# A change to a kernel

A Trainium2 kernel in raw Bass. Each change is traced through the code before it is run; then its result is given, and at the end why.

## The inputs

The reference program's inputs, by name, type and shape:

~~~text
L0_attn_a_x: float32 [32, 256, 128]
L0_attn_a_Wq: float32 [128, 128]
L0_attn_a_Wk: float32 [128, 128]
L0_attn_a_Wq2: float32 [128, 128]
L0_attn_a_Wk2: float32 [128, 128]
L0_attn_a_Wv: float32 [128, 128]
L0_attn_a_Wproj: float32 [128, 128]
L0_attn_b_W_charge: float32 [1, 128]
L0_attn_b_b_charge: float32 [1]
L0_attn_b_W_shell: float32 [64, 128]
L0_attn_b_b_shell: float32 [64]
L0_attn_b_omega: float32 [32, 64]
L0_attn_b_rff_bias: float32 [32]
L0_attn_b_W_combine: float32 [64, 320]
L0_attn_b_W_v: float32 [128, 128]
L0_attn_b_b_v: float32 [128]
L0_attn_b_W_out: float32 [128, 128]
L0_attn_b_b_out: float32 [128]
L0_attn_b_log_temp: float32 []
L0_ffn_centroids: float32 [8, 128]
L0_ffn_ln_g: float32 [128]
L0_ffn_ln_b: float32 [128]
L0_ffn_w1: float32 [8, 128, 512]
L0_ffn_b1: float32 [8, 512]
L0_ffn_w2: float32 [8, 512, 128]
L0_ffn_b2: float32 [8, 128]
~~~

## The kernel

This version passes the check below. Parts that the changes do not touch are left out, as marked.

~~~python
import math
from contextlib import ExitStack
import concourse.bass as bass
from concourse import mybir
F32 = mybir.dt.float32
BF16 = mybir.dt.bfloat16
I32 = mybir.dt.int32
U32 = mybir.dt.uint32
ALU = mybir.AluOpType
ACT = mybir.ActivationFunctionType
AX = mybir.AxisListType
P = 128
D = 128
B, T = 32, 256
TOKENS = B * T
TILES = TOKENS // P
PER = T // P
H = 16
DH = D // H
E = 8
CAP = TOKENS // E
F = 512
FC = F // P
SLOTS = CAP // P
# ... lines 25 to 28 left out
GROUP = 4
PASSES = 8
CANDS = 15
TAKEN = -1.5e38
ROUND = 1.5 * 2.0**23
TWO_PI = (6.28125, 0.0019350051879882812, 3.0199159819567e-07)
PI = 3.1415925
ROOM = 1
def wait_apart(eng, semaphore, value, passed):
    eng.wait_ge(semaphore, value)
    eng.sem_inc(passed, 1)
class Chain:
    def __init__(self, eng, sem):
        self.eng, self.sem, self.n = eng, sem, 0
# ... lines 43 to 48 left out
    def sem(name):
        used.append(nc.alloc_semaphore(name))
        return used[-1]
# ... lines 52 to 66 left out
        norm_rows = nc.dram_tensor("norm_rows", (TOKENS, D), F32, kind="Internal").ap()
        ffn_rows = nc.dram_tensor("ffn_rows", (TOKENS, D), F32, kind="Internal").ap()
# ... lines 69 to 99 left out
def statistics(nc, sem, k, tag, twice=False):
    with ExitStack() as ctx:
        def sb(name, shape, dt=F32):
            return ctx.enter_context(nc.sbuf_tensor(f"{name}_{tag}", shape, dt))
# ... lines 104 to 145 left out
        def sb(name, shape, dt=F32):
            return ctx.enter_context(nc.sbuf_tensor(f"{name}_aa", shape, dt))
        def ps(name):
            return ctx.enter_context(nc.psum_tensor(f"{name}_aa", [P, 512], F32))
# ... lines 150 to 188 left out
        passed = sem("aa_passed")
# ... lines 190 to 214 left out
                def turn(g, par, i, more):
                    if more:
                        queries(g + 1, 1 - par)
# ... lines 218 to 232 left out
                def turn(g, par, i, more):
                    for h in range(H):
                        wait_apart(pool, patt_done, H * g + h + 1, passed)
                        diag = patt[h % 4][:, :].rearrange("p (c q) -> p c q", q=P)[:, 0:3:2, :]
                        pool.affine_select(out=diag, in_=diag, pattern=[[0, 2], [1, P]], compare_op=ALU.is_ge,
                                           fill=0.0, base=0, channel_multiplier=-1).then_inc(masked, 1)
                        if more and h == 8:
                            keys(g + 1, 1 - par)
                        if more and h == 12:
                            queries(g + 1, 1 - par, (spread[par], 256 * i + 256))
# ... lines 243 to 390 left out
def normalise_for_experts(nc, sem, d, k, norm_rows, layer):
# ... lines 392 to 394 left out
    with ExitStack() as ctx:
        def sb(name, shape, dt=F32):
            return ctx.enter_context(nc.sbuf_tensor(f"{name}_{tag}", shape, dt))
        def ps(name):
            return ctx.enter_context(nc.psum_tensor(f"{name}_{tag}", [P, 512], F32))
        k = {**k, "rstd_1": sb("rstd_1", [P, TILES]), "rstd_2": sb("rstd_2", [P, TILES]), "shift_2": sb("shift_2", [P, TILES])}
        statistics(nc, sem, k, tag, twice=True)
        gain = sb("gain", [P, D])
        bias = sb("bias", [P, D])
# ... lines 404 to 408 left out
        p_t = [ps(f"p_t{i}") for i in range(2)]
# ... lines 410 to 420 left out
        rows = norm_rows.rearrange("(n p) d -> p n d", p=P)
# ... lines 422 to 425 left out
        with nc.Block() as block:
            @block.sync
            def _(sp):
# ... lines 429 to 434 left out
                sp.dma_start(bias[:], d["L0_ffn_ln_b"].rearrange("(a d) -> a d", a=1).broadcast_to([P, D])).then_inc(loaded, 16)
                sp.dma_start(cent[:], d["centroids_t"]).then_inc(loaded, 16)
                def turn(g, b, i):
                    sp.wait_ge(norm_done, g + 3)
                    sp.dma_start(rows[:, bass.ds(GROUP * g, GROUP), :], norm[b][:]).then_inc(stored[b], 16)
                plan(sp, turn)
                for counter in stored:
                    sp.wait_ge(counter, ROOM + 16 * (steps // NB))
            @block.vector
            def _(dve):
                dve.wait_ge(loaded, 48)
                def turn(g, b, i):
                    dve.wait_ge(gained_done, g + 1)
                    for j in range(GROUP):
                        n = GROUP * g + j
                        dve.tensor_scalar(raw[b % 2][:, j, :], k["x"][:, n, :], k["rstd_2"][:, bass.ds(n, 1)],
                                          k["shift_2"][:, bass.ds(n, 1)], ALU.mult, ALU.add).then_inc(raw_done, 1)
                    dve.wait_ge(raw_done, GROUP * g + GROUP)
                    dve.wait_ge(norm_done, g + 1)
                    dve.tensor_tensor(gained[b % 2][:], raw[b % 2][:], gain[:, None, :].broadcast_to([P, GROUP, D]),
                                      ALU.mult).then_inc(gained_done, 1)
                plan(dve, turn)
                dve.wait_ge(scored, steps + 2)
                dve.tensor_copy(k["scores"][:, :, :], p_sc[:, :].rearrange("p (n e) -> p e n", e=E)).then_inc(kept, 1)
            @block.gpsimd
            def _(pool):
                pool.wait_ge(loaded, 48)
                def turn(g, b, i):
                    pool.wait_ge(gained_done, g + 3)
                    pool.wait_ge(stored[b], ROOM + 16 * i)
                    pool.wait_ge(turned, g + 1)
                    pool.tensor_tensor(norm[b][:], gained[b % 2][:], bias[:, None, :].broadcast_to([P, GROUP, D]),
                                       ALU.add).then_inc(norm_done, 1)
                plan(pool, turn)
            @block.tensor
            def _(pe):
                pe.wait_ge(loaded, 48)
                def turn(g, b, i):
                    pe.wait_ge(norm_done, g + 3)
                    pe.wait_ge(copied, g + 1)
                    for j in range(GROUP):
                        mm = pe.transpose(p_t[b % 2][:, j * P:(j + 1) * P], norm[b][:, j, :], k["ident"][:])
                    mm.then_inc(turned, 1)
                    pe.wait_ge(copied, g + 3)
                    for j in range(GROUP):
                        mm = pe.matmul(p_sc[:, bass.ds((GROUP * g + j) * E, E)], norm_t[b % 2][:, j, :], cent[:],
                                       start=True, stop=True)
                    mm.then_inc(scored, 1)
                plan(pe, turn)
            @block.scalar
            def _(act):
                def turn(g, b, i):
                    act.wait_ge(raw_done, GROUP * g + GROUP)
                    for j in range(GROUP):
                        n = GROUP * g + j
                        act.activation(k["x"][:, n, :], k["x"][:, n, :], ACT.Identity, bias=k["shift"][:, bass.ds(n, 1)],
                                       scale=k["rstd_1"][:, bass.ds(n, 1)]).then_inc(x_done, 1)
                    act.wait_ge(turned, g + NB + 1)
                    act.wait_ge(scored, g + 1)
                    act.activation(norm_t[b % 2][:], p_t[b % 2][:, :].rearrange("p (j q) -> p j q", j=GROUP),
                                   ACT.Identity).then_inc(copied, 1)
# ... lines 496 to 501 stand in the diff
        def ps(name):
            return ctx.enter_context(nc.psum_tensor(f"{name}_{tag}", [P, 512], F32))
        first_cand = sb("first_cand", [P, CANDS])
        digits = sb("digits", [P, PASSES, CANDS], U32)
        weight = sb("weight", [P, PASSES])
        before = sb("before", [P, P], BF16)
        ones = sb("ones", [P, P], BF16)
        lanes = sb("lanes", [P, P], BF16)
        place = sb("place", [P, TILES, 2, SLOTS], BF16)
        eighth = sb("eighth", [P, 2, SLOTS], BF16)
        ones_f = sb("ones_f", [P, TILES])
        avail = sb("avail", [P, TILES])
        s = sb("s", [P, TILES])
        cand = sb("cand", [P, CANDS], U32)
# ... lines 516 to 539 stand in the diff
        w1 = [sb(f"w1_{i}", [P, F]) for i in range(2)]
        w2 = [sb(f"w2_{i}", [P, FC, D]) for i in range(2)]
        b1 = [sb(f"b1_{i}", [P, FC]) for i in range(2)]
        b2 = [sb(f"b2_{i}", [P, D]) for i in range(2)]
        rows = [sb(f"rows{i}", [P, SLOTS, D]) for i in range(2)]
        rows_t = sb("rows_t", [P, CAP])
        hid = sb("hid", [P, FC, CAP])
# ... lines 547 to 566 stand in the diff
        rt_done = sem(f"rows_turned_{tag}")
        rt_copied = sem(f"rows_t_copied_{tag}")
        up_done = sem(f"up_done_{tag}")
        gelu_done = sem(f"gelu_done_{tag}")
        down_done = sem(f"down_done_{tag}")
        y_copied = sem(f"y_copied_{tag}")
        y_ready = sem(f"y_ready_{tag}")
        scattered = [sem(f"scattered{i}_{tag}") for i in range(2)]
# ... lines 575 to 605 stand in the diff
                    sp.dma_start(b2[par][:], b2_src).then_inc(wl[par], 16)
                plan(sp, turn)
            @block.vector
            def _(dve):
                dve.wait_ge(consts, 16 * 7)
                dve.memset(ones[:], 1.0).then_inc(sv, 1)
# ... lines 612 to 775 stand in the diff
                    for m in range(8):
                        gelu(m)
                    copy_y(0)
                    copy_y(1)
# ... lines 780 to 808 stand in the diff
    per = TILES // steps
    with ExitStack() as ctx:
        buf = [ctx.enter_context(nc.sbuf_tensor(f"buf{i}_{tag}", [P, per, D], F32)) for i in range(4)]
        loaded = [sem(f"rows_loaded{i}_{tag}") for i in range(4)]
        added = sem(f"rows_added_{tag}")
        measured = sem(f"rows_measured_{tag}")
        stored = sem(f"out_stored_{tag}")
        rows = rows_dram.rearrange("(n p) d -> p n d", p=P)
        out_v = out.rearrange("b (t p) d -> p (b t) d", p=P) if out is not None else None
        with nc.Block() as block:
            @block.sync
            def _(sp):
                for g in range(steps):
                    if g >= 4:
                        sp.wait_ge(added, g - 3)
                    sp.dma_start(buf[g % 4][:], rows[:, g * per:(g + 1) * per, :]).then_inc(loaded[g % 4], 16)
            if out is not None:
                @block.scalar
                def _(act):
                    for g in range(steps):
                        act.wait_ge(added, g + 1)
                        act.dma_start(out_v[:, g * per:(g + 1) * per, :], k["x"][:, g * per:(g + 1) * per, :]).then_inc(stored, 16)
                    act.wait_ge(stored, 16 * steps)
            @block.vector
            def _(dve):
                for g in range(steps):
                    dve.wait_ge(loaded[g % 4], 16 * (g // 4) + 16)
                    part = k["x"][:, g * per:(g + 1) * per, :]
                    dve.tensor_tensor(part, part, buf[g % 4][:], ALU.add).then_inc(added, 1)
                    if out is None:
                        dve.wait_ge(added, g + 1)
                        for n in range(g * per, (g + 1) * per):
# ... lines 841 to 851 left out
def features(nc, d, k, sem, values, phases, powers, decay):
    W = FEAT + D
    steps = TILES // GROUP
    with ExitStack() as ctx:
        def sb(name, shape, dt=F32):
            return ctx.enter_context(nc.sbuf_tensor(f"{name}_fe", shape, dt))
        def ps(name):
            return ctx.enter_context(nc.psum_tensor(f"{name}_fe", [P, 512], F32))
# ... lines 860 to 878 left out
        p_t = [ps(f"p_t{i}") for i in range(2)]
# ... lines 880 to 1004 left out
def attend(nc, d, k, sem, values, phases, powers, decay):
    KC = 3
    with ExitStack() as ctx:
        def sb(name, shape, dt=F32):
            return ctx.enter_context(nc.sbuf_tensor(f"{name}_at", shape, dt))
        def ps(name):
            return ctx.enter_context(nc.psum_tensor(f"{name}_at", [P, 512], F32))
# ... lines 1012 to 1033 left out
        p_y = ps("p_y")
# ... lines 1035 to 1054 left out
        passed = sem("at_passed")
# ... lines 1056 to 1060 left out
        with nc.Block() as block:
# ... lines 1062 to 1090 left out
            def _(pe):
# ... lines 1092 to 1094 left out
                def turn(g, par):
# ... lines 1096 to 1115 left out
                    for c in range(3):
                        mm = pe.transpose(p_pt[:, c * P:(c + 1) * P], prob[par][:, c * P:(c + 1) * P], k["ident"][:])
# ... lines 1118 to 1125 left out
                    for t in range(PER):
                        mm = pe.matmul(p_y[:, t * D:(t + 1) * D], o_t[par][:, t * P:(t + 1) * P], w_out[:], start=True, stop=True)
# ... lines 1128 to 1147 left out
            def _(dve):
                def turn(g, par):
# ... lines 1150 to 1152 left out
                    dve.tensor_tensor_reduce(logit[par][:, P:384], p_s[par][:, P:384], decay[:], 1.0, -3.0e38,
                                             ALU.mult, ALU.max, top[par][:, 1:2]).then_inc(l_done, 1)
                    dve.wait_ge(l_done, ROOM + 2 * g + 2)
                    dve.tensor_scalar(ntop[par][:], top[par][:], -1.0, None, ALU.mult).then_inc(n_done, 1)
# ... lines 1157 to 1163 left out
                    for t in range(PER):
                        tile = bass.ds(PER * g + t, 1)
                        xs = k["x"][:, tile, :].rearrange("p a e -> p (a e)")
                        dve.scalar_tensor_tensor(xs, p_y[:, t * D:(t + 1) * D], rmass[par][:, t:t + 1], xs,
                                                 ALU.mult, ALU.add).then_inc(x_done, 1)
                    for t in range(PER):
                        dve.wait_ge(x_done, ROOM + 2 * g + t + 1)
                        tile = bass.ds(PER * g + t, 1)
# ... lines 1172 to 1174 left out
def _layouts(i):
    import numpy as np
    def rope_pair(w):
        t = np.asarray(w).T
        half = np.arange(D).reshape(H, 2, DH // 2)[:, ::-1, :].reshape(D)
        return np.stack([t, t[:, half]], 0)
# ... lines 1181 to 1199 left out
def _constants():
    import numpy as np
    bfloat16 = mybir.dt.np(BF16)
    c = {"c_ident": np.eye(P, dtype=np.float32)}
    inv = 1.0 / 10000.0 ** (np.arange(0, DH, 2, dtype=np.float32) / np.float32(DH))
    freqs = np.outer(np.arange(T, dtype=np.float32), inv.astype(np.float32)).astype(np.float32)
    cos, sin = np.cos(freqs).astype(np.float32).T, np.sin(freqs).astype(np.float32).T
    c["c_rope"] = np.stack([np.tile(np.concatenate([cos, cos]), (H, 1)),
                            np.tile(np.concatenate([sin, -sin]), (H, 1))], 1)
    keys = (np.arange(1, CANDS + 1, dtype=np.uint64) << 28).astype(np.uint32)
    bits = np.where(keys >> 31, keys ^ np.uint32(1 << 31), ~keys)
    c["c_first_cand"] = np.tile(bits.view(np.float32), (P, 1))
    shifts = 28 - 4 * np.arange(PASSES)
    dig = np.stack([(np.arange(1, CANDS + 1, dtype=np.uint64) << int(s)).astype(np.uint32) for s in shifts])
# ... lines 1214 to 1220 stand in the diff
    place[:, :, 1, :] = p[:, None, None]
    c["c_place"] = place.astype(bfloat16)
    c["c_eighth"] = np.tile(np.arange(SLOTS).astype(bfloat16), (P, 2, 1))
    q, m = np.arange(P)[:, None], np.arange(T)[None, :]
    c["c_decay"] = np.exp(np.float32(-0.3) * np.abs(q + P - m).astype(np.float32) / np.float32(10.0)).astype(np.float32)
    c["c_bar"] = np.where(p[:, None] < p[None, :], -1e30, 0.0).astype(bfloat16)
    c["c_ident_b"] = np.eye(P).astype(bfloat16)
    scale = math.sqrt(2.0 / (2 * RFF)) * math.sqrt(math.exp(-0.5))
# ... lines 1229 to 1249 left out
~~~

## The check

Each version is built for the chip and then run in the instruction-level simulator with its race detector on. The run must end, and the outputs must be finite and agree with the reference within bounds. A version can fail by a data race, a semaphore race, a deadlock, NaN or inf, wrong values, a read of memory that it has not written, or a refusal by the build. The simulator fills memory that was never written with NaN and refuses most reads of bytes that still belong to an earlier tile.

## Change 1, to the kernel above

~~~diff
--- before.py
+++ after.py
@@ -496,6 +496,8 @@
                 plan(act, turn)
 def experts(nc, sem, d, k, norm_rows, ffn_rows, layer):
     tag = f"e{layer}"
+    CHUNKS = 8
+    per = TILES // CHUNKS
     with ExitStack() as ctx:
         def sb(name, shape, dt=F32):
             return ctx.enter_context(nc.sbuf_tensor(f"{name}_{tag}", shape, dt))
@@ -516,24 +518,27 @@
         reach = sb("reach", [P, TILES, CANDS], BF16)
         count = sb("count", [P, CANDS])
         passed = sb("passed", [P, CANDS])
-        found_f = sb("found_f", [P, 1])
         found = sb("found", [P, 1], U32)
         prefix = sb("prefix", [P, 1], U32)
         flip = sb("flip", [P, 1], U32)
         above = sb("above", [P, TILES], BF16)
         equal = sb("equal", [P, TILES], BF16)
         total = sb("total", [P, TILES])
+        sure = sb("sure", [P, 1])
         need = sb("need", [P, 1])
         rank = sb("rank", [P, TILES])
         within = sb("within", [P, TILES])
-        chosen = sb("chosen", [P, TILES], BF16)
+        chosen = [sb(f"chosen{i}", [P, TILES], BF16) for i in range(2)]
+        upto = sb("upto", [P, TILES])
+        order = sb("order", [P, TILES])
         slot = sb("slot", [P, TILES])
         slot_i = sb("slot_i", [P, TILES], I32)
         low = sb("low", [P, TILES], I32)
         high = sb("high", [P, TILES], I32)
-        low_f = sb("low_f", [P, TILES])
-        high_f = sb("high_f", [P, TILES])
+        low_b = sb("low_b", [P, TILES], BF16)
+        high_b = sb("high_b", [P, TILES], BF16)
         lane_of = sb("lane_of", [P, TILES, P], BF16)
+        tile_is = sb("tile_is", [P, TILES, 2 * SLOTS], BF16)
         tile_of = sb("tile_of", [P, TILES, 2, SLOTS], BF16)
         tok_hi = sb("tok_hi", [P, SLOTS])
         index = [sb(f"index{i}", [P, SLOTS], U32) for i in range(2)]
@@ -547,20 +552,26 @@
         y = sb("y", [P, SLOTS, D])
         yb = [sb(f"yb{i}", [P, SLOTS, D]) for i in range(2)]
         p_cnt = ps("p_cnt")
-        p_pre = ps("p_pre")
-        p_tot = ps("p_tot")
-        p_idx = ps("p_idx")
+        p_rank = ps("p_rank")
+        p_list = ps("p_list")
         p_t = ps("p_t")
         p_h = [ps(f"p_h{i}") for i in range(2)]
-        p_y = ps("p_y")
+        p_y = [ps(f"p_y{i}") for i in range(2)]
+        p_idx = p_list[:, 2 * TILES:2 * TILES + 2 * SLOTS]
         consts = sem(f"consts_{tag}")
         wl = [sem(f"expert_loaded{i}_{tag}") for i in range(2)]
         reached = sem(f"reached_{tag}")
         counted = sem(f"counted_{tag}")
         sv = sem(f"search_step_{tag}")
+        lv = sem(f"list_step_{tag}")
+        prefixed = sem(f"prefixed_{tag}")
         marked = sem(f"marked_{tag}")
         ranked = sem(f"ranked_{tag}")
-        onehot = sem(f"onehot_{tag}")
+        chosen_done = sem(f"chosen_{tag}")
+        chosen_ranked = sem(f"chosen_ranked_{tag}")
+        slots_done = sem(f"slots_done_{tag}")
+        lanes_done = sem(f"lanes_done_{tag}")
+        tiles_done = sem(f"tiles_done_{tag}")
         listed = sem(f"listed_{tag}")
         index_done = sem(f"index_done_{tag}")
         gathered = [sem(f"gathered{i}_{tag}") for i in range(2)]
@@ -575,31 +586,38 @@
         scatters_seen = sem(f"scatters_seen_{tag}")
         wait_passed = sem(f"passed_{tag}")
         def plan(eng, turn):
-            turn(0, 0, 0, search=True, compute=False)
-            with eng.Fori(0, (E - 2) // 2) as i:
-                turn(2 * i + 1, 1, i, search=True, compute=True)
-                turn(2 * i + 2, 0, i + 1, search=True, compute=True)
-            turn(E - 1, 1, E // 2 - 1, search=False, compute=True)
-            turn(E, 0, E // 2, search=None, compute=True)
-        LINKS = 1 + 6 * PASSES + 2 - 1 + 1 + 6 + 14
+            for e in range(3):
+                turn(e, e % 2, e // 2)
+            with eng.Fori(0, (E - 4) // 2) as i:
+                turn(2 * i + 3, 1, i + 1)
+                turn(2 * i + 4, 0, i + 2)
+            for e in range(E - 1, E + 2):
+                turn(e, e % 2, e // 2)
+        def does(e):
+            if not isinstance(e, int):
+                return True, (e - 1,), True
+            lists = () if e == 0 or e > E - 1 else (e - 1,) if e < E - 1 else (e - 1, e)
+            return e < E - 1, lists, e >= 2
+        MARK_LINKS = 1 + 4 * PASSES + 3 + 1
+        SEARCH_LINKS = MARK_LINKS + 6
+        PREFIXES = PASSES - 2
+        LIST_LINKS = 8
         with nc.Block() as block:
             @block.sync
             def _(sp):
-                for counter in (y_ready, scatters_seen, rt_copied, y_copied, up_done, down_done, rt_done):
-                    sp.sem_inc(counter, ROOM)
                 for dst, src in ((first_cand, "c_first_cand"), (digits, "c_digits"), (weight, "c_weight"),
                                  (before, "c_before"), (lanes, "c_lanes"), (place, "c_place"), (eighth, "c_eighth")):
                     sp.dma_start(dst[:], d[src]).then_inc(consts, 16)
-                def turn(e, par, i, search, compute):
-                    if search is None:
+                def turn(e, par, half):
+                    if isinstance(e, int) and e >= E:
                         return
                     at = bass.ds(e, 1) if not isinstance(e, int) else slice(e, e + 1)
                     w1_src = d["L0_ffn_w1"][at, :, :].rearrange("a p f -> (a p) f")
                     w2_src = d["L0_ffn_w2"][at, :, :].rearrange("a (p c) n -> (a p) c n", c=FC)
                     b1_src = d["L0_ffn_b1"][at, :].rearrange("a (p c) -> (a p) c", c=FC)
                     b2_src = d["L0_ffn_b2"][at, :].broadcast_to([P, D])
-                    if not isinstance(e, int) or e > 0:
-                        sp.wait_ge(y_ready, ROOM + e - 1)
+                    if not isinstance(e, int) or e > 1:
+                        sp.wait_ge(y_ready, e - 1)
                     sp.dma_start(w1[par][:], w1_src).then_inc(wl[par], 16)
                     sp.dma_start(w2[par][:], w2_src).then_inc(wl[par], 16)
                     sp.dma_start(b1[par][:], b1_src).then_inc(wl[par], 16)
@@ -612,164 +630,221 @@
                 dve.memset(ones_f[:], 1.0).then_inc(sv, 1)
                 dve.memset(avail[:], -TAKEN).then_inc(sv, 1)
                 dve.wait_ge(sv, 3)
-                def turn(e, par, i, search, compute):
-                    if search is None:
-                        return
-                    base = 3 + LINKS * e
+                def listing(l, par):
+                    done = [0]
+                    def link(ins):
+                        done[0] += 1
+                        ins.then_inc(lv, 1)
+                        dve.wait_ge(lv, LIST_LINKS * l + done[0])
+                    def slots():
+                        dve.wait_ge(chosen_ranked, l + 1)
+                        link(dve.tensor_tensor_scan(upto[:], ones_f[:], p_list[:, TILES:2 * TILES], 0.0, ALU.mult, ALU.add))
+                        link(dve.tensor_tensor(order[:], upto[:], p_list[:, 0:TILES], ALU.add))
+                        link(dve.scalar_tensor_tensor(slot[:], order[:], 1.0, chosen[par][:], ALU.add, ALU.mult))
+                    def parts():
+                        link(dve.tensor_scalar(slot_i[:], slot[:], -1.0, None, ALU.add))
+                        dve.tensor_scalar(low[:], slot_i[:], P - 1, None, ALU.bitwise_and).then_inc(lv, 1)
+                        done[0] += 1
+                        link(dve.tensor_scalar(high[:], slot_i[:], 7, None, ALU.arith_shift_right))
+                    def narrow():
+                        dve.tensor_copy(low_b[:], low[:]).then_inc(lv, 1)
+                        done[0] += 1
+                        link(dve.tensor_copy(high_b[:], high[:]))
+                        if not isinstance(l, int) or l > 0:
+                            dve.wait_ge(tiles_done, l)
+                        dve.tensor_tensor(tile_is[:], high_b[:, :, None].broadcast_to([P, TILES, 2 * SLOTS]),
+                                          eighth[:].rearrange("p a b -> p (a b)")[:, None, :].broadcast_to([P, TILES, 2 * SLOTS]),
+                                          ALU.is_equal).then_inc(slots_done, 1)
+                    def lane_chunk(c):
+                        if c == 0 and (not isinstance(l, int) or l > 0):
+                            dve.wait_ge(listed, l)
+                        part = slice(c * per, (c + 1) * per)
+                        dve.tensor_tensor(lane_of[:, part, :], low_b[:, part, None].broadcast_to([P, per, P]),
+                                          lanes[:, None, :].broadcast_to([P, per, P]), ALU.is_equal).then_inc(lanes_done, 1)
+                    def result():
+                        dve.wait_ge(listed, l + 1)
+                        if not isinstance(l, int) or l > 1:
+                            dve.wait_ge(scatters_seen, l - 1)
+                        dve.tensor_scalar(tok_hi[:], p_idx[:, 0:SLOTS], float(P), None, ALU.mult).then_inc(index_done, 1)
+                        dve.wait_ge(index_done, 2 * l + 1)
+                        dve.tensor_tensor(index[par][:], tok_hi[:], p_idx[:, SLOTS:2 * SLOTS], ALU.add).then_inc(index_done, 1)
+                        assert done[0] == LIST_LINKS, done
+                    return slots, parts, narrow, lane_chunk, result
+                def turn(e, par, half):
+                    seek, lists, _ = does(e)
                     done = [0]
                     def link(ins):
                         done[0] += 1
                         ins.then_inc(sv, 1)
-                        dve.wait_ge(sv, base + done[0])
+                        dve.wait_ge(sv, 3 + SEARCH_LINKS * e + done[0])
+                    if isinstance(e, int) and e >= E:
+                        return
                     at = bass.ds(e, 1) if not isinstance(e, int) else slice(e, e + 1)
-                    if search:
-                        link(dve.tensor_tensor(s[:], k["scores"][:, at, :].rearrange("p a n -> p (a n)"), avail[:], ALU.min))
-                        for n in range(PASSES):
-                            c = (first_cand[:] if n == 0 else cand[:].bitcast(F32))[:, None, :].broadcast_to([P, TILES, CANDS])
-                            dve.tensor_tensor(reach[:], s[:, :, None].broadcast_to([P, TILES, CANDS]), c,
-                                              ALU.is_ge).then_inc(reached, 1)
-                            dve.wait_ge(counted, PASSES * e + n + 1)
-                            link(dve.tensor_reduce(count[:], p_cnt[:, 0:8 * CANDS].rearrange("p (n c) -> p c n", c=CANDS), AX.X, ALU.add))
-                            link(dve.tensor_scalar(passed[:], count[:], float(CAP), weight[:, n:n + 1], ALU.is_ge, ALU.mult))
-                            link(dve.tensor_reduce(found_f[:], passed[:], AX.X, ALU.add))
-                            link(dve.tensor_copy(found[:], found_f[:]))
-                            if n == 0:
-                                link(dve.tensor_scalar(flip[:].bitcast(I32), found[:].bitcast(I32), -1, 31, ALU.bitwise_xor, ALU.arith_shift_right))
-                                link(dve.tensor_scalar(flip[:].bitcast(I32), flip[:].bitcast(I32), -2**31, None, ALU.bitwise_or))
-                                link(dve.tensor_tensor(prefix[:], found[:], flip[:], ALU.bitwise_xor))
-                            else:
-                                link(dve.tensor_tensor(prefix[:], prefix[:], found[:], ALU.bitwise_xor))
-                            if n + 1 < PASSES:
-                                link(dve.tensor_scalar(cand[:], digits[:, n + 1, :], prefix[:, 0:1], None, ALU.bitwise_xor))
-                        limit = prefix[:].bitcast(F32)
-                        link(dve.tensor_scalar(above[:], s[:], limit, None, ALU.is_gt))
-                        dve.tensor_scalar(equal[:], s[:], limit, None, ALU.is_equal).then_inc(marked, 1)
-                        dve.wait_ge(ranked, 2 * e + 1)
-                        link(dve.tensor_reduce(need[:], p_idx[:, 0:TILES], AX.X, ALU.add))
-                        link(dve.tensor_scalar(need[:], need[:], -1.0, float(CAP), ALU.mult, ALU.add))
-                        link(dve.tensor_tensor_scan(total[:], ones_f[:], p_tot[:, 0:TILES], 0.0, ALU.mult, ALU.add))
-                        link(dve.tensor_tensor(rank[:], total[:], p_tot[:, 0:TILES], ALU.subtract))
-                        link(dve.tensor_tensor(rank[:], rank[:], p_pre[:, 0:TILES], ALU.add))
-                        link(dve.scalar_tensor_tensor(within[:], rank[:], need[:, 0:1], equal[:], ALU.is_lt, ALU.mult))
-                        dve.tensor_tensor(chosen[:], within[:], above[:], ALU.add).then_inc(marked, 1)
-                    else:
-                        dve.tensor_scalar(chosen[:], avail[:], 0.0, None, ALU.is_gt).then_inc(marked, 1)
-                    dve.wait_ge(ranked, 2 * e + 2 if search else 2 * E - 1)
-                    link(dve.tensor_tensor_scan(total[:], ones_f[:], p_tot[:, 0:TILES], 0.0, ALU.mult, ALU.add))
-                    link(dve.tensor_tensor(rank[:], total[:], p_tot[:, 0:TILES], ALU.subtract))
-                    link(dve.tensor_tensor(rank[:], rank[:], p_pre[:, 0:TILES], ALU.add))
-                    link(dve.scalar_tensor_tensor(slot[:], rank[:], 1.0, chosen[:], ALU.add, ALU.mult))
-                    link(dve.tensor_scalar(slot_i[:], slot[:], -1.0, None, ALU.add))
-                    link(dve.tensor_scalar(low[:], slot_i[:], P - 1, None, ALU.bitwise_and))
-                    link(dve.tensor_scalar(high[:], slot_i[:], 7, None, ALU.arith_shift_right))
-                    link(dve.tensor_copy(low_f[:], low[:]))
-                    link(dve.tensor_copy(high_f[:], high[:]))
-                    link(dve.tensor_tensor(lane_of[:], low_f[:, :, None].broadcast_to([P, TILES, P]),
-                                           lanes[:, None, :].broadcast_to([P, TILES, P]), ALU.is_equal))
-                    link(dve.tensor_tensor(tile_of[:].rearrange("p n a b -> p n (a b)"), high_f[:, :, None].broadcast_to([P, TILES, 2 * SLOTS]),
-                                           eighth[:].rearrange("p a b -> p (a b)")[:, None, :].broadcast_to([P, TILES, 2 * SLOTS]), ALU.is_equal))
-                    dve.tensor_tensor(tile_of[:], tile_of[:], place[:], ALU.mult).then_inc(onehot, 1)
-                    link(dve.tensor_scalar(slot[:], chosen[:], 2 * TAKEN, -TAKEN, ALU.mult, ALU.add))
-                    link(dve.tensor_tensor(avail[:], avail[:], slot[:], ALU.min))
-                    dve.wait_ge(listed, e + 1)
-                    if not isinstance(e, int) or e > 0:
-                        dve.wait_ge(scatters_seen, ROOM + e - 1)
-                    link(dve.tensor_scalar(tok_hi[:], p_idx[:, 0:SLOTS], float(P), None, ALU.mult))
-                    dve.tensor_tensor(index[par][:], tok_hi[:], p_idx[:, SLOTS:2 * SLOTS], ALU.add).then_inc(index_done, 1)
-                    assert not search or done[0] == LINKS, done
+                    if not seek:
+                        dve.tensor_scalar(chosen[par][:], avail[:], 0.0, None, ALU.is_gt).then_inc(chosen_done, 1)
+                        for l in lists:
+                            slots, parts, narrow, lane_chunk, result = listing(l, l % 2)
+                            slots(), parts(), narrow()
+                            for c in range(CHUNKS):
+                                lane_chunk(c)
+                            result()
+                        return
+                    windows = [[] for _ in range(PASSES)]
+                    if lists:
+                        slots, parts, narrow, lane_chunk, result = listing(lists[0], 1 - par)
+                        chunks = [lambda c=c: lane_chunk(c) for c in range(CHUNKS)]
+                        windows = [[slots], [parts, narrow], chunks[0:2], chunks[2:4], chunks[4:6], chunks[6:8], [], [result]]
+                    link(dve.tensor_tensor(s[:], k["scores"][:, at, :].rearrange("p a n -> p (a n)"), avail[:], ALU.min))
+                    for n in range(PASSES):
+                        c = (first_cand[:] if n == 0 else cand[:].bitcast(F32))[:, None, :].broadcast_to([P, TILES, CANDS])
+                        dve.tensor_tensor(reach[:], s[:, :, None].broadcast_to([P, TILES, CANDS]), c,
+                                          ALU.is_ge).then_inc(reached, 1)
+                        for piece in windows[n]:
+                            piece()
+                        dve.wait_ge(counted, PASSES * e + n + 1)
+                        link(dve.tensor_reduce(count[:], p_cnt[:, 0:8 * CANDS].rearrange("p (n c) -> p c n", c=CANDS), AX.X, ALU.add))
+                        link(dve.tensor_scalar(passed[:], count[:], float(CAP), weight[:, n:n + 1], ALU.is_ge, ALU.mult))
+                        with nc.allow_low_precision(reason="a digit times its weight is exact in both"):
+                            link(dve.tensor_reduce(found[:], passed[:], AX.X, ALU.add))
+                        if n == 0:
+                            link(dve.tensor_scalar(flip[:].bitcast(I32), found[:].bitcast(I32), -1, 31, ALU.bitwise_xor, ALU.arith_shift_right))
+                            link(dve.tensor_scalar(flip[:].bitcast(I32), flip[:].bitcast(I32), -2**31, None, ALU.bitwise_or))
+                            link(dve.tensor_tensor(prefix[:], found[:], flip[:], ALU.bitwise_xor))
+                            link(dve.tensor_scalar(cand[:], digits[:, 1, :], prefix[:, 0:1], None, ALU.bitwise_xor))
+                        elif n + 1 < PASSES:
+                            link(dve.tensor_scalar(cand[:], digits[:, n + 1, :], prefix[:, 0:1], found[:, 0:1],
+                                                   ALU.bitwise_xor, ALU.bitwise_xor))
+                            dve.tensor_tensor(prefix[:], prefix[:], found[:], ALU.bitwise_xor).then_inc(prefixed, 1)
+                            dve.wait_ge(prefixed, PREFIXES * e + n)
+                        else:
+                            link(dve.tensor_tensor(prefix[:], prefix[:], found[:], ALU.bitwise_xor))
+                    limit = prefix[:].bitcast(F32)
+                    dve.tensor_scalar(equal[:], s[:], limit, None, ALU.is_equal).then_inc(marked, 1)
+                    link(dve.tensor_scalar(above[:], s[:], limit, None, ALU.is_gt))
+                    dve.wait_ge(ranked, e + 1)
+                    link(dve.tensor_reduce(sure[:], p_rank[:, 2 * TILES:3 * TILES], AX.X, ALU.add))
+                    link(dve.tensor_scalar(need[:], sure[:], -1.0, float(CAP), ALU.mult, ALU.add))
+                    link(dve.tensor_tensor_scan(total[:], ones_f[:], p_rank[:, TILES:2 * TILES], 0.0, ALU.mult, ALU.add))
+                    link(dve.tensor_tensor(rank[:], total[:], p_rank[:, 0:TILES], ALU.add))
+                    link(dve.scalar_tensor_tensor(within[:], rank[:], need[:, 0:1], equal[:], ALU.is_lt, ALU.mult))
+                    dve.tensor_tensor(chosen[par][:], within[:], above[:], ALU.add).then_inc(chosen_done, 1)
+                    dve.wait_ge(chosen_done, e + 1)
+                    link(dve.scalar_tensor_tensor(avail[:], chosen[par][:], 2 * TAKEN, avail[:], ALU.mult, ALU.add))
+                    assert done[0] == SEARCH_LINKS, done
                 plan(dve, turn)
             @block.tensor
             def _(pe):
                 pe.wait_ge(consts, 16 * 7)
                 pe.wait_ge(sv, 3)
-                def turn(e, par, i, search, compute):
-                    o = 1 - par
-                    oi = i if par == 1 else i - 1
-                    c = e - 1
-                    def turn_rows(half):
-                        if half == 0:
-                            pe.wait_ge(gathered[o], 16 * SLOTS * (oi + 1))
-                            pe.wait_ge(wl[o], 64 * (oi + 1))
-                        pe.wait_ge(rt_copied, ROOM + 2 * c + half)
+                def turn(e, par, half):
+                    seek, lists, compute = does(e)
+                    c = e - 2
+                    def turn_rows(h):
+                        if h == 0:
+                            pe.wait_ge(gathered[par], 16 * SLOTS * half)
+                            pe.wait_ge(wl[par], 64 * half)
+                        if not isinstance(e, int) or c > 0 or h > 0:
+                            pe.wait_ge(rt_copied, 2 * c + h)
                         for j in range(4):
-                            mm = pe.transpose(p_t[:, j * P:(j + 1) * P], rows[o][:, 4 * half + j, :], k["ident"][:])
+                            mm = pe.transpose(p_t[:, j * P:(j + 1) * P], rows[par][:, 4 * h + j, :], k["ident"][:])
                         mm.then_inc(rt_done, 1)
                     def up(m):
-                        f, half = m % FC, m // FC
-                        pe.wait_ge(rt_copied, ROOM + 2 * c + half + 1)
+                        f, h = m % FC, m // FC
+                        pe.wait_ge(rt_copied, 2 * c + h + 1)
                         if m >= 2:
                             pe.wait_ge(gelu_done, 8 * c + m - 1)
-                        pe.matmul(p_h[m % 2][:], w1[o][:, f:F:FC], rows_t[:, half * 512:(half + 1) * 512],
+                        pe.matmul(p_h[m % 2][:], w1[par][:, f:F:FC], rows_t[:, h * 512:(h + 1) * 512],
                                   start=True, stop=True).then_inc(up_done, 1)
                     def down(t):
                         pe.wait_ge(gelu_done, 8 * c + (4 if t < 4 else 8))
-                        if t % 4 == 0:
-                            pe.wait_ge(y_copied, ROOM + 2 * c + t // 4)
+                        if t % 4 == 0 and (not isinstance(e, int) or c > 0):
+                            pe.wait_ge(y_copied, 2 * c - 1 + t // 4)
                         for f in range(FC):
-                            mm = pe.matmul(p_y[:, (t % 4) * D:(t % 4 + 1) * D], hid[:, f, t * P:(t + 1) * P], w2[o][:, f, :],
+                            mm = pe.matmul(p_y[t // 4][:, (t % 4) * D:(t % 4 + 1) * D], hid[:, f, t * P:(t + 1) * P], w2[par][:, f, :],
                                            start=(f == 0), stop=(f == FC - 1))
                         if t % 4 == 3:
                             mm.then_inc(down_done, 1)
-                    def ranks(marks, value):
-                        pe.wait_ge(marked, value)
-                        pe.matmul(p_pre[:, 0:TILES], before[:], marks[:], start=True, stop=True)
-                        return pe.matmul(p_tot[:, 0:TILES], ones[:], marks[:], start=True, stop=True)
-                    def choose():
-                        if search:
-                            ranks(equal, 2 * e + 1)
-                            pe.matmul(p_idx[:, 0:TILES], ones[:], above[:], start=True, stop=True).then_inc(ranked, 1)
-                            ranks(chosen, 2 * e + 2).then_inc(ranked, 1)
-                        else:
-                            ranks(chosen, 2 * E - 1).then_inc(ranked, 1)
-                        pe.wait_ge(onehot, e + 1)
-                        for n in range(TILES):
-                            mm = pe.matmul(p_idx[:, 0:2 * SLOTS], lane_of[:, n, :], tile_of[:, n, :, :].rearrange("p a b -> p (a b)"),
-                                           start=(n == 0), stop=(n == TILES - 1))
-                        mm.then_inc(listed, 1)
-                    pieces = [[], [lambda: turn_rows(0)], [lambda: turn_rows(1), lambda: up(0), lambda: up(1)],
-                              [lambda: up(2), lambda: up(3)], [lambda: up(4), lambda: up(5)],
-                              [lambda: up(6), lambda: up(7), lambda: down(0)],
-                              [lambda: down(1), lambda: down(2), lambda: down(3)],
-                              [lambda: down(4), lambda: down(5), lambda: down(6), lambda: down(7)]]
-                    if search is False:
-                        choose()
+                    def list_chunk(l, n):
+                        pe.wait_ge(lanes_done, CHUNKS * l + n + 1)
+                        if n == 0:
+                            pe.wait_ge(tiles_done, l + 1)
+                        for t in range(n * per, (n + 1) * per):
+                            mm = pe.matmul(p_idx, lane_of[:, t, :], tile_of[:, t, :, :].rearrange("p a b -> p (a b)"),
+                                           start=(t == 0), stop=(t == TILES - 1))
+                        if n == CHUNKS - 1:
+                            mm.then_inc(listed, 1)
+                    def rank_chosen(l, lpar):
+                        pe.wait_ge(chosen_done, l + 1)
+                        if not isinstance(l, int) or l > 0:
+                            pe.wait_ge(index_done, 2 * l)
+                        pe.matmul(p_list[:, 0:TILES], before[:], chosen[lpar][:], start=True, stop=True)
+                        pe.matmul(p_list[:, TILES:2 * TILES], ones[:], chosen[lpar][:], start=True, stop=True).then_inc(chosen_ranked, 1)
+                    pieces = [[] for _ in range(PASSES + 2)]
+                    if compute:
+                        pieces = [[lambda: turn_rows(0)], [lambda: turn_rows(1), lambda: up(0)],
+                                  [lambda: up(1), lambda: up(2)], [lambda: up(3), lambda: up(4)],
+                                  [lambda: up(5), lambda: up(6)], [lambda: up(7), lambda: down(0)],
+                                  [lambda: down(1), lambda: down(2)], [lambda: down(3), lambda: down(4)],
+                                  [lambda: down(5)], [lambda: down(6), lambda: down(7)]]
+                    if not seek:
+                        for l in lists:
+                            if l == E - 1:
+                                rank_chosen(l, l % 2)
+                            for n in range(CHUNKS):
+                                list_chunk(l, n)
+                        for piece in sum(pieces, []):
+                            piece()
+                        return
+                    if lists:
+                        l = lists[0]
+                        for n in range(2, 6):
+                            pieces[n + 1] = [lambda n=n: list_chunk(l, 2 * n - 4), lambda n=n: list_chunk(l, 2 * n - 3)] + pieces[n + 1]
                     for n in range(PASSES):
-                        if search:
-                            pe.wait_ge(reached, PASSES * e + n + 1)
-                            for q in range(8):
-                                mm = pe.matmul(p_cnt[:, 0:8 * CANDS], ones[:],
-                                               reach[:, q * 8:(q + 1) * 8, :].rearrange("p n c -> p (n c)"),
-                                               start=(q == 0), stop=(q == 7))
-                            mm.then_inc(counted, 1)
-                        if compute:
-                            for piece in pieces[n]:
-                                piece()
-                    if search:
-                        choose()
+                        pe.wait_ge(reached, PASSES * e + n + 1)
+                        for q in range(8):
+                            mm = pe.matmul(p_cnt[:, 0:8 * CANDS], ones[:],
+                                           reach[:, q * 8:(q + 1) * 8, :].rearrange("p n c -> p (n c)"),
+                                           start=(q == 0), stop=(q == 7))
+                        mm.then_inc(counted, 1)
+                        for piece in pieces[n]:
+                            piece()
+                    pe.wait_ge(marked, e + 1)
+                    pe.matmul(p_rank[:, 0:TILES], before[:], equal[:], start=True, stop=True)
+                    pe.matmul(p_rank[:, TILES:2 * TILES], ones[:], equal[:], start=True, stop=True)
+                    pe.wait_ge(sv, 3 + SEARCH_LINKS * e + MARK_LINKS)
+                    pe.matmul(p_rank[:, 2 * TILES:3 * TILES], ones[:], above[:], start=True, stop=True).then_inc(ranked, 1)
+                    for piece in pieces[PASSES]:
+                        piece()
+                    rank_chosen(e, par)
+                    for piece in pieces[PASSES + 1]:
+                        piece()
                 plan(pe, turn)
             @block.scalar
             def _(act):
-                def turn(e, par, i, search, compute):
+                def turn(e, par, half):
+                    _, _, compute = does(e)
                     if not compute:
                         return
-                    o = 1 - par
-                    oi = i if par == 1 else i - 1
-                    c = e - 1
-                    def copy_rows(half):
-                        act.wait_ge(rt_done, ROOM + 2 * c + half + 1)
-                        act.wait_ge(up_done, ROOM + 8 * c)
-                        act.activation(rows_t[:, half * 512:(half + 1) * 512], p_t[:], ACT.Identity).then_inc(rt_copied, 1)
+                    c = e - 2
+                    later = not isinstance(e, int) or c > 0
+                    def copy_rows(h):
+                        act.wait_ge(rt_done, 2 * c + h + 1)
+                        if later:
+                            act.wait_ge(up_done, 8 * c)
+                        act.activation(rows_t[:, h * 512:(h + 1) * 512], p_t[:], ACT.Identity).then_inc(rt_copied, 1)
                     def gelu(m):
-                        f, half = m % FC, m // FC
-                        act.wait_ge(up_done, ROOM + 8 * c + m + 1)
-                        act.wait_ge(down_done, ROOM + 2 * c)
-                        act.wait_ge(wl[o], 64 * (oi + 1))
-                        act.activation(hid[:, f, half * 512:(half + 1) * 512], p_h[m % 2][:], ACT.Gelu_apprx_tanh,
-                                       bias=b1[o][:, f:f + 1]).then_inc(gelu_done, 1)
-                    def copy_y(half):
-                        act.wait_ge(down_done, ROOM + 2 * c + half + 1)
-                        act.wait_ge(y_ready, ROOM + c)
-                        act.activation(y[:, 4 * half:4 * half + 4, :], p_y[:, :].rearrange("p (t n) -> p t n", n=D),
+                        f, h = m % FC, m // FC
+                        act.wait_ge(up_done, 8 * c + m + 1)
+                        if later:
+                            act.wait_ge(down_done, 2 * c)
+                        act.wait_ge(wl[par], 64 * half)
+                        act.activation(hid[:, f, h * 512:(h + 1) * 512], p_h[m % 2][:], ACT.Gelu_apprx_tanh,
+                                       bias=b1[par][:, f:f + 1]).then_inc(gelu_done, 1)
+                    def copy_y(h):
+                        act.wait_ge(down_done, 2 * c + h + 1)
+                        if later:
+                            act.wait_ge(y_ready, c)
+                        act.activation(y[:, 4 * h:4 * h + 4, :], p_y[h][:, :].rearrange("p (t n) -> p t n", n=D),
                                        ACT.Identity).then_inc(y_copied, 1)
                     copy_rows(0)
                     copy_rows(1)
@@ -780,29 +855,44 @@
                 plan(act, turn)
             @block.gpsimd
             def _(pool):
-                def turn(e, par, i, search, compute):
+                pool.wait_ge(consts, 16 * 7)
+                def tiles(l):
+                    pool.wait_ge(slots_done, l + 1)
+                    if not isinstance(l, int) or l > 0:
+                        pool.wait_ge(listed, l)
+                    pool.tensor_tensor(tile_of[:].rearrange("p n a b -> p n (a b)"), tile_is[:],
+                                       place[:].rearrange("p n a b -> p n (a b)"), ALU.mult).then_inc(tiles_done, 1)
+                def gather(l, lpar, seen):
+                    if not isinstance(l, int) or l > 1:
+                        pool.wait_ge(scattered[lpar], 16 * SLOTS * seen)
+                        pool.sem_inc(scatters_seen, 1)
+                        pool.wait_ge(rt_done, 2 * l - 2)
+                    wait_apart(pool, index_done, 2 * l + 2, wait_passed)
+                    for j in range(SLOTS):
+                        pool.indirect_dma_start(rows[lpar][:, j, :], None, norm_rows,
+                                                bass.IndirectOffsetOnAxis(ap=index[lpar][:, j:j + 1], axis=0)).then_inc(gathered[lpar], 16)
+                def scatter(c, par, half):
+                    pool.wait_ge(y_copied, 2 * c + 2)
+                    pool.wait_ge(wl[par], 64 * half)
+                    pool.tensor_tensor(yb[par][:], y[:], b2[par][:, None, :].broadcast_to([P, SLOTS, D]), ALU.add).then_inc(y_ready, 1)
+                    wait_apart(pool, y_ready, c + 1, wait_passed)
+                    for j in range(SLOTS):
+                        pool.indirect_dma_start(ffn_rows, bass.IndirectOffsetOnAxis(ap=index[par][:, j:j + 1], axis=0),
+                                                yb[par][:, j, :], None).then_inc(scattered[par], 16)
+                def turn(e, par, half):
+                    _, lists, compute = does(e)
+                    if lists:
+                        tiles(lists[0])
+                        gather(lists[0], 1 - par, half - 1 + par)
+                    for l in lists[1:]:
+                        tiles(l)
                     if compute:
-                        o = 1 - par
-                        oi = i if par == 1 else i - 1
-                        c = e - 1
-                        pool.wait_ge(y_copied, ROOM + 2 * c + 2)
-                        pool.wait_ge(wl[o], 64 * (oi + 1))
-                        pool.tensor_tensor(yb[o][:], y[:], b2[o][:, None, :].broadcast_to([P, SLOTS, D]), ALU.add).then_inc(y_ready, 1)
-                        wait_apart(pool, y_ready, ROOM + c + 1, wait_passed)
-                        for j in range(SLOTS):
-                            pool.indirect_dma_start(ffn_rows, bass.IndirectOffsetOnAxis(ap=index[o][:, j:j + 1], axis=0),
-                                                    yb[o][:, j, :], None).then_inc(scattered[o], 16)
-                    if search is not None:
-                        if compute:
-                            pool.wait_ge(rt_done, ROOM + 2 * e - 2)
-                        wait_apart(pool, index_done, e + 1, wait_passed)
-                        for j in range(SLOTS):
-                            pool.indirect_dma_start(rows[par][:, j, :], None, norm_rows,
-                                                    bass.IndirectOffsetOnAxis(ap=index[par][:, j:j + 1], axis=0)).then_inc(gathered[par], 16)
-                    if compute:
-                        pool.wait_ge(scattered[o], 16 * SLOTS * (oi + 1))
-                        pool.sem_inc(scatters_seen, 1)
+                        scatter(e - 2, par, half)
+                    for l in lists[1:]:
+                        gather(l, par, half)
                 plan(pool, turn)
+                for par in range(2):
+                    pool.wait_ge(scattered[par], 16 * SLOTS * (E // 2))
 def add_rows(nc, sem, k, rows_dram, out, layer):
     tag = f"r{layer}"
     steps = 8
@@ -1214,7 +1304,7 @@
     c["c_digits"] = np.tile(dig, (P, 1, 1))
     c["c_weight"] = np.tile((2.0 ** shifts).astype(np.float32), (P, 1))
     p = np.arange(P)
-    c["c_before"] = (p[:, None] < p[None, :]).astype(bfloat16)
+    c["c_before"] = ((p[:, None] < p[None, :]) - 1.0).astype(bfloat16)
     c["c_lanes"] = np.tile(p.astype(bfloat16), (P, 1))
     place = np.zeros((P, TILES, 2, SLOTS), np.float32)
     place[:, :, 0, :] = np.arange(TILES)[None, :, None]
~~~

### Trace

1. Hunks, in order.
 - `CHUNKS = 8`, `per = 8`.
 - SBUF: `found_f`, `low_f` and `high_f` leave; `sure`, two `chosen`, `upto`, `order`, `low_b`, `high_b` and `tile_is` enter.
 - PSUM: `p_cnt, p_rank, p_list, p_t, p_h×2, p_y×2`; `p_idx` becomes columns 128..143 of `p_list`.
 - Semaphores: `lv`, `prefixed`, `chosen_done`, `chosen_ranked`, `slots_done`, `lanes_done` and `tiles_done` enter; `onehot` and the ROOM offsets leave.
 - `plan`/`does`: turn e searches e, lists e-1, computes e-2.
 - All five queues are rewritten.
 - `c_before` becomes (p<q)-1.

2. Space. PSUM has eight full-bank tiles before and after, which fits the eight banks. SBUF grows by about 2.4 KiB, mostly `tile_is` (64·16·2 = 2048 bytes). The full total cannot be formed, and the growth is small.

3. Plan. With E = 8, turns 0, 1, 2 are unrolled. The loop has i = 0, 1 and gives (3,1,1), (4,0,2), (5,1,2), (6,0,3). Then 7, 8, 9 follow with half 3, 4, 4. So half is e//2 throughout. `does` gives lists (6, 7) at turn 7 and none at 8, 9. Inside the loop True, (e-1), True is right for 3..6.

4. Do the link counts match? Search: `s` 1; pass 0 has 7; passes 1..6 have 4 each, 24; pass 7 has 4; sum 36. `above` makes 37 = 1+32+3+1 = `MARK_LINKS`. Then `sure, need, total, rank, within, avail` make 43 = `SEARCH_LINKS`. `prefixed` rises once for n = 1..6, matching `PREFIXES * e + n`. Listing: 3+3+2 = 8 = `LIST_LINKS`. PE's wait of 3+43e+37 is met exactly by `above`.

5. Digit arithmetic. `cand` takes `digits ^ prefix ^ found` before the prefix is updated, which equals the old value. Its link is waited before `prefix` is written, and `prefixed` is waited before the next use. Both pointer scalars are U32, so they share a dtype, as the Trainium skill (DVE scalar operands) requires; bitwise mode keeps raw bits. `tensor_reduce(found[:], ...)` converts an fp32 sum, at most 15·2^28, below 2^32. It stands inside `allow_low_precision`, so the builder's precision check is addressed.

6. Rank algebra. The `before` matmul now gives (marks below q) minus the tile total. The inclusive scan plus that is the exclusive rank the old subtract produced. -1 and 0 are exact in bf16. `order = upto + p_list[0:64]` has one PSUM operand, as do both scans. Other uses of `c_before` would lie in left-out lines; none is printed.

7. `avail`: chosen gives -3e38 + 1.5e38 = -1.5e38, finite. Could a taken token be chosen again, giving -inf? At e = 6 there are still 2048 free tokens against CAP 1024, so the limit stays among free scores. `chosen_done ≥ e+1` is waited before `chosen` is read on the same engine.

8. One-hots. Unchosen: slot 0, `slot_i` -1, low 127, high -1; `tile_is` is zero there. Values 0..127 and 0..7 are exact in bf16. `tile_is` is written whole by DVE before `slots_done`; Pool waits `slots_done, l + 1`, multiplies by `place` (Pool waits consts) and increments `tiles_done`. `tile_of` is rewritten only after `listed, l`; `tile_is` after `tiles_done, l`; `lane_of` after `listed, l`. All operands on Pool are SBUF.

9. Does sharing the `p_list` bank break the accumulation in `p_idx`? A start clears the bank's written-bits per quadrant (the Trainium skill's PSUM page). Chunks 0..7 of l run in `pieces[3]` to `pieces[6]` of turn l+1. `rank_chosen(e)` comes after pass 7, so no start falls inside the open group. It also waits `index_done, 2 * l`: at l = 1 that is 2, both reads of list 0. At turn 7 list 6 finishes, `rank_chosen(7)` waits 14, then list 7 opens.

10. Bank collisions on `p_list`: DVE reads columns 0..127 in `slots`, every link waited, before the first `lanes_done`, which gates PE's `p_idx` writes. `result` reads after `listed`, and PE's next write is gated as in step 9. `p_rank` is read after `ranked`; PE rewrites it after the next turn's `marked`. `p_cnt` alternates through `reached` and `counted`.

11. Two-slot `chosen`: turn e writes e%2; its last readers are `rank_chosen(e-2)` and `slots(e-2)` in turn e-1, after `chosen_ranked`. Turn 7 writes slot 1, whose list 5 was sliced in turn 6.

12. Weights. Turn e loads slot e%2 after `y_ready ≥ e-1`, expert e-2 finished. Turn 2 waits 1. PE for c = e-2 waits `wl ≥ 64*half`: c = 0 gives 64, c = 7 gives 256. No later load of that parity can be out before its y add, so the count is unambiguous.

13. Gather and scatter. l = 2: e = 3, seen = 1, scatter of expert 0. l = 3: e = 4, seen = 1. l = 4: seen 2. l = 6: 3. l = 7 passes half 3, expert 5, whose scatter precedes it in turn 7. `rows` waits `rt_done 2l-2`. `scatters_seen` reaches l-1 before DVE rewrites `index`. Is `yb` safe? c = e-2 needs scatter e-4, waited in the gather of turn e-1; c = 6 by gather 6, c = 7 by gather 7. Completion is taken from full counts, as the DMA page requires. The tail waits 512 on both parities.

14. Compute counts without ROOM. `rt_copied 2c+h`, skipped only at c = h = 0. `y_copied 2c-1+t//4`: c = 1, t = 0 wants 1, t = 4 wants 2, matching each `p_y` half's last copy. `up(0)` and `up(1)` reuse `p_h` after PE itself waited for the prior gelu 8 in `down`. `copy_rows` waits `up_done 8c`, gelu waits `down_done 2c`, `copy_y` waits `y_ready c`. The ROOM increments are gone and no printed wait in `experts` still adds ROOM.

15. Deadlock? Middle turn e: DVE issues chunks 0, 1 in window 2, PE wants them after pass 3. Pool's `tiles` needs scatter e-3 finished, whose downs close PE's turn e-1. `result` in window 7 needs `listed` (PE `pieces[6]`) and `scatters_seen` (Pool, from scatter e-3 already issued). Turn 7: PE lists 6, ranks 7, lists 7, computes 5; Pool does tiles 6, gather 6, tiles 7, scatter 5, gather 7; DVE's `result(7)` waits for scatter 5, which needs nothing further from DVE. No cycle.

16. DVE pairs issued without a wait: `low` then `high` read only `slot_i`; `low_b` then `high_b` read finished inputs, and the link counts both. `equal` is read by DVE only after `ranked`, which follows PE's `marked`.

17. Weighing: no fault followed. The riskiest new access is `p_idx` sharing a bank with the rank matmuls, closed by `pe.wait_ge(index_done, 2 * l)` and the placement of `rank_chosen` after the last chunk. The remaining doubt is the builder's view of the direct U32 reduce. The forecast is a pass.

Verdict before the run: it passes the check (chance of passing: 86 in 100).

### Result

The version passed the check.

## Why change 1 passed

A near version deadlocked:

~~~text
DeadlockException: Deadlock detected!
simulate(): machine quiescent with 8 timeline(s) still parked — deadlock:
  Core 0: PL waits for an instruction of its own.
  The program has branches, so an instruction said to be still to come may never run.
  Core 0: PL is stuck at I-6310 (EventSemaphore, just before kernel.py:874): scattered1_e0 (Sem127) is 256 and must be >= 384. PL I-6345 (DMACopy, kernel.py:883) would add 16, but comes 22 instructions after this wait, on the same engine; 15 more instructions would add to it.
[cut]
~~~

From that version to this one:

~~~diff
--- before.py
+++ after.py
@@ -857,30 +857,38 @@
             def _(pool):
                 pool.wait_ge(consts, 16 * 7)
+                def tiles(l):
+                    pool.wait_ge(slots_done, l + 1)
+                    if not isinstance(l, int) or l > 0:
+                        pool.wait_ge(listed, l)
+                    pool.tensor_tensor(tile_of[:].rearrange("p n a b -> p n (a b)"), tile_is[:],
+                                       place[:].rearrange("p n a b -> p n (a b)"), ALU.mult).then_inc(tiles_done, 1)
+                def gather(l, lpar, seen):
+                    if not isinstance(l, int) or l > 1:
+                        pool.wait_ge(scattered[lpar], 16 * SLOTS * seen)
+                        pool.sem_inc(scatters_seen, 1)
+                        pool.wait_ge(rt_done, 2 * l - 2)
+                    wait_apart(pool, index_done, 2 * l + 2, wait_passed)
+                    for j in range(SLOTS):
+                        pool.indirect_dma_start(rows[lpar][:, j, :], None, norm_rows,
+                                                bass.IndirectOffsetOnAxis(ap=index[lpar][:, j:j + 1], axis=0)).then_inc(gathered[lpar], 16)
+                def scatter(c, par, half):
+                    pool.wait_ge(y_copied, 2 * c + 2)
+                    pool.wait_ge(wl[par], 64 * half)
+                    pool.tensor_tensor(yb[par][:], y[:], b2[par][:, None, :].broadcast_to([P, SLOTS, D]), ALU.add).then_inc(y_ready, 1)
+                    wait_apart(pool, y_ready, c + 1, wait_passed)
+                    for j in range(SLOTS):
+                        pool.indirect_dma_start(ffn_rows, bass.IndirectOffsetOnAxis(ap=index[par][:, j:j + 1], axis=0),
+                                                yb[par][:, j, :], None).then_inc(scattered[par], 16)
                 def turn(e, par, half):
                     _, lists, compute = does(e)
-                    for l in lists:
-                        lpar = 1 - par if not isinstance(l, int) else l % 2
-                        pool.wait_ge(slots_done, l + 1)
-                        if not isinstance(l, int) or l > 0:
-                            pool.wait_ge(listed, l)
-                        pool.tensor_tensor(tile_of[:].rearrange("p n a b -> p n (a b)"), tile_is[:],
-                                           place[:].rearrange("p n a b -> p n (a b)"), ALU.mult).then_inc(tiles_done, 1)
-                        if not isinstance(l, int) or l > 1:
-                            pool.wait_ge(scattered[lpar], 16 * SLOTS * ((half if lpar == par else half + par - 1)))
-                            pool.sem_inc(scatters_seen, 1)
-                            pool.wait_ge(rt_done, 2 * l - 2)
-                        wait_apart(pool, index_done, 2 * l + 2, wait_passed)
-                        for j in range(SLOTS):
-                            pool.indirect_dma_start(rows[lpar][:, j, :], None, norm_rows,
-                                                    bass.IndirectOffsetOnAxis(ap=index[lpar][:, j:j + 1], axis=0)).then_inc(gathered[lpar], 16)
+                    if lists:
+                        tiles(lists[0])
+                        gather(lists[0], 1 - par, half - 1 + par)
+                    for l in lists[1:]:
+                        tiles(l)
                     if compute:
-                        c = e - 2
-                        pool.wait_ge(y_copied, 2 * c + 2)
-                        pool.wait_ge(wl[par], 64 * half)
-                        pool.tensor_tensor(yb[par][:], y[:], b2[par][:, None, :].broadcast_to([P, SLOTS, D]), ALU.add).then_inc(y_ready, 1)
-                        wait_apart(pool, y_ready, c + 1, wait_passed)
-                        for j in range(SLOTS):
-                            pool.indirect_dma_start(ffn_rows, bass.IndirectOffsetOnAxis(ap=index[par][:, j:j + 1], axis=0),
-                                                    yb[par][:, j, :], None).then_inc(scattered[par], 16)
+                        scatter(e - 2, par, half)
+                    for l in lists[1:]:
+                        gather(l, par, half)
                 plan(pool, turn)
                 for par in range(2):
~~~

The easiest place to break is turn 7, the only turn with two lists: `does(7)` gives `(6, 7)` with compute for expert 5, par 1, half 3.

`gather(7)` waits `scattered[1]` at `16 * SLOTS * seen` = 16·8·3 = 384. Before that turn, experts 1 and 3 have brought it to 256; expert 5's scatter supplies the last 128. The near version ran both lists through one loop ahead of the compute block, so Pool waited for increments it would issue itself later. The message names this exactly: `scattered1_e0` is 256, must be >= 384, and I-6345 comes 22 instructions after the wait on the same engine. The rule, from message and code, is that an in-order queue cannot pass a wait met only by its own later instructions.

The passing version puts `scatter(e - 2, par, half)` before `gather(l, par, half)`. `tiles(l)` for list 7 stays before the scatter, and by the code it must: PE lists 7 before computing expert 5, `list_chunk` waits `tiles_done`, and the scatter waits `y_copied`. Moving all of list 7 behind the scatter would close another cycle (not run). `result(7)` needs `scatters_seen` 6, which `gather(7)` supplies before it waits for `index_done` 16.

On a chip. No chip run of this version is shown, and a pass in the simulator leaves that open.

The trace in hindsight. The forecast was right. Step 15 decided it, with step 13: it wrote Pool's turn 7 as "tiles 6, gather 6, tiles 7, scatter 5, gather 7", and step 13 put expert 5's scatter before the wait for half 3.

Step 15 is false in "Pool's `tiles` needs scatter e-3 finished": `tiles` waits only `slots_done` and `listed` and stands behind that scatter's issue; its completion is awaited later, in `gather`.

Step 17 ranked the `p_list` bank as the riskiest access, while the near version failed by the Pool order, which step 17 did not name. Its doubt about the U32 reduce is settled for the build by the pass. Step 6 left other users of `c_before` to left-out lines; step 2 could form no SBUF total.

To carry over. When a software pipeline is deepened and its drain turn does two items at once, compute each semaphore target in that turn and check that no engine waits for increments its own later instructions supply. Check also which half of the work other engines need earlier.
